# Layer norm, attention, MLP, two windowed-attention layers and final norm per batch

A Trainium2 kernel in raw Bass, and a series of changes to it. Each change is traced through the code, then its result is given.

The kernel records instructions and semaphore waits into five Python queues, one per engine, and `Queue.play` emits them. A setup block loads the weights and tables and folds the scales; a `Fori` then runs one turn for each of 8 batches. In a turn `sync` loads `x_in`, PE computes into eight PSUM banks, and the ScalarE, VectorE and GpSimd queues evacuate, normalise and rotate, ending with a store of `x_out`. Within a turn, order comes from `Tick` waits on counting semaphores and from `free[b]`, which holds the last readers of bank `b`. Between turns, `sync` waits for every event to reach its count, clears the semaphores, and an all-engine barrier follows.

## The inputs

The reference program's inputs, by name, type and shape:

~~~text
L0_attn_x: float32 [8, 512, 128]
L0_attn_Wq: float32 [128, 128]
L0_attn_bq: float32 [128]
L0_attn_Wk: float32 [128, 128]
L0_attn_bk: float32 [128]
L0_attn_Wv: float32 [64, 128]
L0_attn_bv: float32 [64]
L0_attn_Wqv: float32 [512, 128]
L0_attn_bqv: float32 [512]
L0_attn_Ws: float32 [1, 40]
L0_attn_bs: float32 [1]
L0_attn_Wf: float32 [128, 128]
L0_attn_bf: float32 [128]
L0_attn_Wr1: float32 [256, 128]
L0_attn_br1: float32 [256]
L0_attn_Wr2: float32 [128, 256]
L0_attn_br2: float32 [128]
L0_attn_g1: float32 [128]
L0_attn_b1: float32 [128]
L0_attn_g2: float32 [128]
L0_attn_b2: float32 [128]
L0_ffn_wqkv: float32 [2, 128, 1536]
L0_ffn_q_scale: float32 [2, 64]
L0_ffn_k_scale: float32 [2, 64]
L0_ffn_wo: float32 [2, 512, 128]
L0_ffn_ln_g: float32 [2, 128]
L0_ffn_ln_b: float32 [2, 128]
L0_ffn_w1: float32 [2, 128, 682]
L0_ffn_b1: float32 [2, 682]
L0_ffn_w2: float32 [2, 341, 128]
L0_ffn_b2: float32 [2, 128]
~~~

## The kernel

This version passes the check below. Parts that the changes do not touch are left out, as marked.

~~~python
from contextlib import ExitStack
import numpy as np
import concourse.bass as bass
from concourse import mybir
F32 = mybir.dt.float32
BF16 = mybir.dt.bfloat16
ALU = mybir.AluOpType
ACT = mybir.ActivationFunctionType
AX = mybir.AxisListType.X
P = 128
B, S, D = 8, 512, 128
T = S // P
EPS = 1e-5
H, HD = 16, 8
R = 8
QK = 32
RV = R * HD
QUADS = H // 4
VC = 96
SPLIT = 3
NPROD = SPLIT * SPLIT * HD
GUARD = 96
LAYERS = 2
NH, DH = 8, 64
INNER = NH * DH
WIN = 64
PAIRS = NH // 2
HID = 341
HCH = [(0, 128), (128, 128), (256, HID - 256)]
MASKED = -3.0e38
class Event:
    def __init__(self, sem, step=1):
        self.sem, self.step, self.n = sem, step, 0
class Tick:
    def __init__(self, event, n):
        self.event, self.n = event, n
class Queue:
    def __init__(self):
        self.items = []
    def do(self, make, event=None):
        self.items.append((make, event))
        if event is None:
            return None
        event.n += event.step
        return Tick(event, event.n)
    def wait(self, *ticks):
        for t in ticks:
            if t is not None:
                self.items.append((None, t))
    def then(self, make, event):
        t = self.do(make, event)
        self.wait(t)
        return t
    def play(self, eng, turn):
        for make, x in self.items:
            if make is None:
                eng.wait_ge(x.event.sem, x.n)
            else:
                ins = make(eng, turn)
                if x is not None:
                    ins.then_inc(x.sem, x.step)
def build(nc, t, out):
    ctx = ExitStack()
    with ctx:
        def sb(name, shape, dt=F32):
            return ctx.enter_context(nc.sbuf_tensor(name, shape, dt))
        def event(name, step=1):
            ev = Event(ctx.enter_context(nc.semaphore(name)), step)
            events.append(ev)
            return ev
        events = []
        bank = [ctx.enter_context(nc.psum_tensor(f"bank{i}", [P, 512], F32)) for i in range(8)]
        free = [None] * 8
        ident = sb("ident", [P, P])
        identb = sb("identb", [P, P], BF16)
        negm_half = sb("neg_half", [P, 64])
        wq = sb("wq", [P, D]); wk = sb("wk", [P, D]); wv_all = sb("wv_all", [P, VC])
        wf = sb("wf", [P, D]); wr1 = sb("wr1", [P, 2 * D]); wr2 = sb("wr2", [P, 2, D])
        bias_v = sb("bias_v", [P, VC]); bias_f = sb("bias_f", [P, D]); bias_r2 = sb("bias_r2", [P, D])
        cols = sb("cols", [P, 32])
        ws = sb("ws", [P, HD + QK]); bs = sb("bs", [P, 1])
        wqkv = [sb(f"wqkv{l}", [P, 3 * INNER]) for l in range(LAYERS)]
        wo = [sb(f"wo{l}", [P, PAIRS, D]) for l in range(LAYERS)]
        w1 = [sb(f"w1_{l}", [P, 2 * HID]) for l in range(LAYERS)]
        w2 = [sb(f"w2_{l}", [P, 3, D]) for l in range(LAYERS)]
        bias_2 = [sb(f"bias_2_{l}", [P, D]) for l in range(LAYERS)]
        rot = [sb(f"rot{l}", [P, 4, T, DH]) for l in range(LAYERS)]
        mask = sb("mask", [P, 3, 512], BF16)
        x_in = sb("x_in", [P, T, D])
        x_a = sb("x_a", [P, T, D]); x_b = sb("x_b", [P, T, D]); x_mid = sb("x_mid", [P, T, D])
        x_out = sb("x_out", [P, T, D])
        normed = sb("normed", [P, T, D])
        stats = sb("stats", [P, T, 6]); moments = sb("moments", [P, T, 2]); rstd = sb("rstd", [P, T])
        feat = sb("feat", [P, S])
        q32 = sb("q32", [P, S]); k32 = sb("k32", [P, S])
# ... lines 96 to 112 left out
        at = [0]
        def over(*shape):
            n = int(np.prod(shape))
            v = flat[:, at[0]:at[0] + n]
            at[0] += n
            assert at[0] <= 5 * T * S
            names = "abcd"[:len(shape)]
            return v.rearrange(f"p ({' '.join(names)}) -> p {' '.join(names)}",
                               **{c: s for c, s in zip(names, shape)}) if len(shape) > 1 else v
        k_all = over(PAIRS, WIN + S)
        v_odd = over(T, INNER)
        o_all = over(PAIRS, S)
        v_even = sb("v_even", [P, T + 1, INNER])
        q_diag = sb("q_diag", [P, 2, PAIRS, 2, P])
        qn = over(2, INNER); sq = over(2, INNER); t1 = over(INNER)
        q_rot = sb("q_rot", [P, 2, INNER])
        ss = sb("ss", [P, 2, NH]); rn = sb("rn", [P, 2, NH])
        wmax = sb("wmax", [P, 2, PAIRS]); wsum = sb("wsum", [P, 2, PAIRS]); wrec = sb("wrec", [P, 2, PAIRS])
        pw = sb("pw", [P, 2, PAIRS, P]); pt = sb("pt", [P, 2, PAIRS, P])
        gate = sb("gate", [P, 3, S])
        qscr = nc.dram_tensor("parts_scratch", [2, SPLIT, P, S], BF16, kind="Internal").ap()
        pe, act, dve, pool, sp = Queue(), Queue(), Queue(), Queue(), Queue()
        e_const = event("e_const", 16)
        e_load = event("e_setup_load", 16)
        s_dve = event("e_setup_dve")
        s_pool = event("e_setup_pool")
        def load(q, dst, src, ev=e_load):
            return q.do(lambda e, i: e.dma_start(dst, src), ev)
        wqv_tmp = prod[:, :, :, :, :].rearrange("p t h r d -> p (t h r d)")
        bqv_tmp = q32[:, :]
        sv = raw[:, 0, :]
        rot_src = raw[:, 1, :].rearrange("p (c t d) -> p c t d", c=2, t=4)[:, :, :, :]
        tab = probs[:, 4, 0:2, :].rearrange("p a (b t d) -> p (a b) t d", t=T, d=DH)
        scl = probs[:, 4, 2, 0:8 * DH].rearrange("p (l c d) -> p l c d", l=LAYERS, c=4)
        loads = [
            (ident, t["ident"]), (identb, t["identb"]), (mask[:, :, :], t["mask"]),
            (wq, t["WqT"]), (wk, t["WkT"]), (wv_all[:, 0:RV], t["WvT"]), (wqv_tmp, t["WqvT"]),
            (wf, t["WfT"]), (wr1, t["Wr1T"]), (wr2[:, :, :], t["Wr2T"]),
            (bias_v[:, 0:RV], t["bv"].partition_broadcast(P)), (bqv_tmp, t["bqv"].partition_broadcast(P)),
            (bias_f, t["bf"].partition_broadcast(P)), (bias_r2, t["br2"].partition_broadcast(P)),
# ... lines 153 to 155 left out
        ]
        for l in range(LAYERS):
            loads += [
                (wqkv[l], t["wqkv"][l]), (wo[l][:, :, :], t["wo"][l].rearrange("(c p) n -> p c n", p=P)),
# ... lines 160 to 164 left out
            for half in range(2):
                for c, (o, n) in enumerate(HCH):
                    loads.append((cols[0:n, 10 + 8 * l + 3 * half + c:11 + 8 * l + 3 * half + c],
                                  t["fb1"][l, half * HID + o:half * HID + o + n]))
        loads += [(tab[:, c, :, :], t["tables"][c]) for c in range(4)]
        for l in range(LAYERS):
            for which, name in enumerate(("q_scale", "k_scale")):
                loads.append((scl[:, l, 2 * which, :], t[name][l].partition_broadcast(P)))
                for a in range(2):
                    loads.append((scl[:, l, 2 * which + 1, 32 * a:32 * a + 32],
                                  t[name][l, 32 * (1 - a):32 * (2 - a)].partition_broadcast(P)))
        for dst, src in loads:
            load(sp, dst if not hasattr(dst, "name") else dst[:, :], src)
        loaded = Tick(e_load, e_load.n)
        init = [
            (dve, stack["q"][:, :, :], 0.0), (dve, stack["k"][:, :, :], 0.0),
            (pool, v_even[:, :, :], 0.0), (pool, q_diag[:, :, :, :, :], 0.0),
            (pool, negm_half[:, :], -0.5), (pool, wv_all[:, RV:VC], 0.0), (pool, bias_v[:, RV:VC], 0.0),
        ]
        for q, dst, val in init:
            q.then(lambda e, i, dst=dst, val=val: e.memset(dst, val), s_dve if q is dve else s_pool)
        dve.then(lambda e, i: e.memset(stack["k"][GUARD:GUARD + 2, :, :], 1.0), s_dve)
        padded = Tick(s_pool, s_pool.n)
        dve.wait(loaded, padded)
        def fold(src, n, width, part, dst):
            view = src.rearrange("p (g w) -> p g w", w=width)
            tmp = sv[:, 0:n * width].rearrange("p (g w) -> p g w", w=width)
            coef = ws[:, part:part + width].unsqueeze(1).broadcast_to([P, n, width])
            dve.then(lambda e, i: e.tensor_tensor(tmp, view, coef, ALU.mult), s_dve)
            dve.then(lambda e, i: e.tensor_reduce(dst, tmp, AX, ALU.add), s_dve)
# ... lines 195 to 197 left out
        fold(wqv_tmp, H, QK, 0, wv_all[:, o:o + H])
        fold(bqv_tmp, H, QK, 0, bias_v[:, o:o + H])
        for w in (wv_all, bias_v):
            dve.then(lambda e, i, w=w: e.tensor_scalar(w[:, o:o + H], w[:, o:o + H], float(QK) ** -0.5, None,
                                                       ALU.mult), s_dve)
        dve.then(lambda e, i: e.tensor_scalar(bias_v[:, o:o + H], bias_v[:, o:o + H], bs[:, 0:1], None, ALU.add),
                 s_dve)
        for l in range(LAYERS):
            for c in range(4):
                dve.then(lambda e, i, c=c, l=l: e.tensor_tensor(
                    rot[l][:, c, :, :], tab[:, c, :, :], scl[:, l, c, :].unsqueeze(1).broadcast_to([P, T, DH]),
                    ALU.mult), s_dve)
        ready = [Tick(s_dve, s_dve.n), Tick(s_pool, s_pool.n), Tick(e_load, e_load.n)]
        for q in (pe, act, dve, pool, sp):
            q.wait(*ready)
        setup_events = list(events)
        setup = dict(tensor=pe, scalar=act, vector=dve, gpsimd=pool, sync=sp)
        pe, act, dve, pool, sp = Queue(), Queue(), Queue(), Queue(), Queue()
        last_read = {}
        e_x = event("e_x", 16)
        e_pe = {}
        def ev(name, step=1):
            if name not in e_pe:
                e_pe[name] = event(name, step)
            return e_pe[name]
        def take(b):
            if free[b]:
                pe.wait(*free[b])
        def mm(b_out, lhsT, rhs, start, stop, event=None):
            return pe.do(lambda e, i: e.matmul(b_out, lhsT, rhs, start=start, stop=stop,
                                               skip_group_check=True), event)
        def transpose(dst, src, n, event=None):
            return pe.do(lambda e, i: e.transpose(dst, src, ident[0:n, 0:n]), event)
        def A(q, dst, src, fn, event, **kw):
            return q.do(lambda e, i: e.activation(dst, src, fn, **kw), event)
        def tt(q, dst, a, b, op, event=None):
            return q.do(lambda e, i: e.tensor_tensor(dst, a, b, op), event)
        def norm(src, dst, tag, src_ready):
            st, mo, rs = ev(f"{tag}_stats"), ev(f"{tag}_moments"), ev(f"{tag}_rstd")
            dve.wait(src_ready)
            ts = [dve.do(lambda e, i, j=j: e.bn_stats(stats[:, j, :], src[:, j, :]), st) for j in range(T)]
            dve.wait(ts[-1])
            ts = [dve.do(lambda e, i, j=j: e.bn_aggr(moments[:, j, :], stats[:, j, :]), mo) for j in range(T)]
            pool.wait(ts[-1])
            a = pool.then(lambda e, i: e.tensor_scalar(rstd[:, :], moments[:, :, 1], EPS, None, ALU.add), rs)
            a = pool.then(lambda e, i: e.tensor_tensor(rstd[:, :], rstd[:, :], negm_half[:, 0:T], ALU.pow), rs)
            dve.wait(a, ts[-1])
            done = ev(f"{tag}_normed")
            for j in range(T):
                last = dve.do(lambda e, i, j=j: e.tensor_scalar(
                    dst[:, j, :], src[:, j, :], moments[:, j, 0:1], rstd[:, j:j + 1],
                    ALU.subtract, ALU.mult), done)
            return last
        def to_feat(b, src, tag, src_ready):
            pe.wait(src_ready)
            take(b)
            e = ev(f"{tag}_turned")
            for j in range(T):
                last = transpose(bank[b][:, j * P:(j + 1) * P], src[:, j, :], P, e if j == T - 1 else None)
            return last
        sp_x = sp.do(lambda e, i: e.dma_start(x_in[:, :, :], t["x"][i].rearrange("(t p) d -> p t d", p=P)), e_x)
        n1 = norm(x_in, normed, "ln1", sp_x)
        tf = to_feat(0, normed, "ln1", n1)
# ... lines 261 to 263 left out
        free[0] = [xf]
        pe.wait(xf)
        take(1)
        m = mm(bank[1][:, :], wq[:, :], feat[:, :], True, True, ev("qk_proj"))
        dve.wait(m)
        s = float(HD) ** -0.5
# ... lines 270 to 272 left out
        take(2)
        m = mm(bank[2][:, :], wk[:, :], feat[:, :], True, True, ev("qk_proj"))
        dve.wait(m)
        kd = dve.do(lambda e, i: e.tensor_scalar(k32[:, :], bank[2][:, :], cols[:, 1:2], None, ALU.add),
# ... lines 277 to 279 left out
        for j in range(T):
            m = mm(bank[3][:, j * VC:(j + 1) * VC], feat[:, j * P:(j + 1) * P], wv_all[:, :], True, True,
                   ev("v_proj") if j == T - 1 else None)
        dve.wait(m)
        bv = dve.do(lambda e, i: e.tensor_tensor(
            v_tok[:, :, :], bank[3][:, 0:T * VC].rearrange("p (t c) -> p t c", t=T),
            bias_v[:, :].unsqueeze(1).broadcast_to([P, T, VC]), ALU.add), ev("v_biased"))
        free[3] = [bv]
        pool.wait(bv)
        pool.then(lambda e, i: e.tensor_copy(pick_q[:, :, :], v_tok[:, :, RV + R:RV + R + H]), ev("v_ones"))
        pool.then(lambda e, i: e.memset(v_tok[:, :, RV + R:VC], 0.0), ev("v_ones"))
        v_done = pool.then(lambda e, i: e.memset(v_tok[:, :, RV + R:RV + R + 1], 1.0), ev("v_ones"))
        for src, ready_, name, idx in ((q32, qd, "q", 0), (k32, kd, "k", 1)):
            e = ev(f"{name}_split")
# ... lines 294 to 299 left out
            last = dve.then(lambda e_, i, pr=pr: e_.tensor_tensor(pr[:, 2, :], rest[:, :], pr[:, 1, :],
                                                                  ALU.subtract), e)
            sp.wait(last)
            w = sp.do(lambda e_, i, pr=pr, idx=idx: e_.dma_start(
                qscr[idx].rearrange("a p n -> p a n"), pr[:, :, :]), ev(f"{name}_to_scratch", 16))
            sp.wait(w)
            for a in range(SPLIT):
                for c in range(SPLIT):
# ... lines 308 to 317 left out
        S_BANKS, T_BANKS, RAW, SMALL, TOK, MISC = (0, 1), (2, 3), 4, 5, 6, 7
        pe.wait(q_st, k_st)
        e_s, e_m = ev("scores"), ev("row_max")
        e_t, e_p = ev("scores_t"), ev("probs")
# ... lines 322 to 339 left out
        def guard(g):
            pe.wait(max_tick[4 * g + 3])
            take(MISC)
            m = transpose(bank[MISC][0:16, 0:P], rowmax[:, g % 2, :], P, ev("max_turned"))
# ... lines 344 to 352 left out
            free[MISC] = [r]
            sp.wait(r)
            for a in range(2):
                d = sp.do(lambda e, i, g=g, a=a: e.dma_start(
# ... lines 357 to 359 left out
        def scores_t(h):
            g = h // 4
            if h % 4 == 0:
                pe.wait(guard_tick[g, "sent"])
            slot = h % 5
            for j in range(T):
# ... lines 366 to 379 left out
        def values(h0):
            pe.wait(prob_tick[h0 + 1], v_done)
            take(RAW)
            for j in range(T):
# ... lines 384 to 394 left out
        def weights(g):
# ... lines 396 to 406 left out
            free[SMALL] = [r]
            pe.wait(r)
            take(TOK)
            for j in range(T):
# ... lines 411 to 436 left out
        def combine(pair):
            g, half = divmod(pair, 2)
            pe.wait(raw_tick[pair, "out"])
            take(TOK)
            for j in range(T):
# ... lines 442 to 458 left out
        over_read = []
        pe_over = len(act.items)
        for h in range(4):
            scores(h)
# ... lines 463 to 479 left out
        free[0] = [r]
        pe.wait(r)
        take(1)
        for j in range(T):
            m = mm(bank[1][:, j * P:(j + 1) * P], feat[:, j * P:(j + 1) * P], wf[:, :], True, True,
                   ev("wf") if j == T - 1 else None)
        b1v = bank[1][:, :].rearrange("p (t d) -> p t d", t=T)
        row = lambda a: a[:, :].unsqueeze(1).broadcast_to([P, T, D])
# ... lines 488 to 500 left out
        both = dve.then(lambda e_, i: e_.tensor_tensor(x_a[:, :, :], x_a[:, :, :], row(bias_r2), ALU.add), e)
        pe.wait(r)
        for c in range(2):
            take(2 + c)
            m = mm(bank[2 + c][:, :], wr1[:, c * P:(c + 1) * P], feat[:, :], True, True, ev("mlp1"))
            act.wait(m)
            r = A(act, hid[:, c, :], bank[2 + c][:, :], ACT.Relu, ev("relu"), bias=cols[:, 6 + c:7 + c])
            free[2 + c] = [r]
        pe.wait(r)
        take(1)
        for j in range(T):
            for c in range(2):
                m = mm(bank[1][:, j * P:(j + 1) * P], hid[:, c, j * P:(j + 1) * P], wr2[:, c, :], c == 0, c == 1,
                       ev("mlp2") if j == T - 1 and c == 1 else None)
        dve.wait(m)
        r = dve.then(lambda e_, i: e_.tensor_tensor(x_a[:, :, :], x_a[:, :, :], b1v, ALU.add), e)
        free[1] = [r]
        x_done = norm(x_a, x_b, "ln3", r)
        QB, KB, VB, TB, W_BANKS, PTB, OB = 0, 1, 2, 3, (4, 5), 6, 7
        half2 = lambda v: v.rearrange("p (h a d) -> p h a d", a=2, d=DH // 2)
        wt = {}
        zero_pad = ev("k_pad")
        dve.wait(x_done)
        kz = dve.do(lambda e_, i: e_.memset(k_all[:, :, 0:WIN], 0.0), zero_pad)
        def layer(l, x_done):
            L = f"l{l}_"
            x_l, x_n = (x_b, x_mid) if l == 0 else (x_mid, x_out)
            c0 = 8 + 8 * l
            def shifted(b, tag, ready_):
                act.wait(ready_)
                z = act.do(lambda e_, i: e_.memzero(feat[64:P, 0:1]), ev(tag))
                A(act, feat[0:64, :], bank[b][0:64, :], ACT.Copy, ev(tag))
                r = A(act, feat[64:P, 1:S], bank[b][64:P, 0:S - 1], ACT.Copy, ev(tag))
                free[b] = [r]
                return r
            tf = to_feat(0, x_l, L + "x", x_done)
            hf = shifted(0, L + "shift", tf)
            def project(j):
                pe.wait(hf)
                for b in (QB, KB, VB):
                    take(b)
                    m = mm(bank[b][:, :], feat[:, j * P:(j + 1) * P], wqkv[l][:, b * INNER:(b + 1) * INNER],
                           True, True, ev("qkv"))
                    wt[b] = m
                act.wait(wt[QB])
# ... lines 546 to 554 left out
                free[VB] = [vo]
                pool.wait(vo)
                if ("pve", j) in wt:
                    pool.wait(wt["pve", j])
                if ("pve", j + 1) in wt:
                    pool.wait(wt["pve", j + 1])
                pool.then(lambda e_, i, j=j: e_.tensor_copy(v_even[0:64, j, :], v_odd[0:64, j, :]), ev("v_even"))
                wt["ve", j] = pool.then(lambda e_, i, j=j: e_.tensor_copy(v_even[64:P, j + 1, :],
                                                                        v_odd[64:P, j, :]), ev("v_even"))
                dve.wait(s_)
                if "rn" in wt:
                    dve.wait(wt["rn"])
                wt["ss"] = dve.do(lambda e_, i: e_.tensor_reduce(
                    ss[:, :, :], sq[:, :, :].rearrange("p a (h d) -> p a h d", d=DH), AX, ALU.add), ev("sumsq"))
                pool.wait(wt["ss"])
                if "qn" in wt:
                    pool.wait(wt["qn"])
                fs = ss[:, :, :].rearrange("p a h -> p (a h)")
                fr = rn[:, :, :].rearrange("p a h -> p (a h)")
                pool.then(lambda e_, i: e_.tensor_scalar(fr, fs, 1e-24, None, ALU.max), ev("rnorm"))
                r = wt["rn"] = pool.then(lambda e_, i: e_.tensor_tensor(fr, fr, negm_half[:, 0:2 * NH], ALU.pow),
                                       ev("rnorm"))
                dve.wait(r)
                for a, b in ((0, QB), (1, KB)):
                    e_ = ev("rotate")
                    if ("qnr", a) in wt:
                        dve.wait(wt["qnr", a])
                    n_ = dve.then(lambda e2, i, a=a, b=b: e2.tensor_tensor(
                        qn[:, a, :].rearrange("p (h d) -> p h d", d=DH),
                        bank[b][:, :].rearrange("p (h d) -> p h d", d=DH),
                        rn[:, a, :].unsqueeze(2).broadcast_to([P, NH, DH]), ALU.mult), e_)
                    free[b] = [n_]
                    wt["qn"] = n_
                    pool.wait(n_)
                    if ("qt", a) in wt:
                        pool.wait(wt["qt", a])
                    r1 = pool.then(lambda e2, i, a=a, j=j: e2.tensor_tensor(
                        q_rot[:, a, :].rearrange("p (h d) -> p h d", d=DH),
                        qn[:, a, :].rearrange("p (h d) -> p h d", d=DH),
                        rot[l][:, 2 * a, j, :].unsqueeze(1).broadcast_to([P, NH, DH]), ALU.mult), ev("rot_cos"))
                    v, w = half2(qn[:, a, :]), half2(t1[:, :])
                    for u in range(2):
                        sn = rot[l][:, 2 * a + 1, j, 32 * u:32 * u + 32].unsqueeze(1).broadcast_to([P, NH, 32])
                        r2 = dve.do(lambda e2, i, u=u, v=v, w=w, sn=sn: e2.tensor_tensor(
                            w[:, :, u, :], v[:, :, 1 - u, :], sn, ALU.mult), e_)
                    wt["qnr", a] = r1
                    dve.wait(r1, r2)
                    wt["rot", a] = dve.then(lambda e2, i, a=a: e2.tensor_tensor(
                        q_rot[:, a, :], q_rot[:, a, :], t1[:, :], ALU.add), e_)
            def turn(j):
                for a in range(2):
                    pe.wait(wt["rot", a])
                    take(TB)
                    for pr_ in range(PAIRS):
                        m = transpose(bank[TB][:, pr_ * P:(pr_ + 1) * P], q_rot[:, a, pr_ * P:(pr_ + 1) * P], P,
                                      ev("qk_turned") if pr_ == PAIRS - 1 else None)
                    wt["qt", a] = m
                    if a == 0:
# ... lines 613 to 619 left out
                        wt["q ready"] = r
                    else:
                        dve.wait(m)
                        if l or j:
# ... lines 624 to 631 left out
            def window(w):
                j, odd = divmod(w, 2)
                b = W_BANKS[w % 2]
                n = w % 2
                pe.wait(wt["q ready"], wt["k ready"], kz)
                take(b)
                mk = 0 if odd else (2 if w == 0 else 1)
                mm(bank[b][:, :], identb[:, :], mask[:, mk, :], True, False)
                for c in range(PAIRS):
                    keys = k_all[:, c, w * WIN:(w + 2) * WIN]
                    for u in range(1 if odd else 2):
                        kk = keys if odd else keys[:, (1 - u) * WIN:(2 - u) * WIN]
                        oo = bank[b][:, c * P:(c + 1) * P] if odd else bank[b][:, c * P + u * WIN:c * P + (u + 1) * WIN]
                        last = bool(c == PAIRS - 1 and (odd or u == 1))
                        m = mm(oo, q_diag[:, j % 2, c, odd, :], kk, False, last, ev("w_scores") if last else None)
                wt["qd", j % 2] = m
                wt["ksr", j] = m
# ... lines 649 to 670 left out
                r = wt["ws", n] = dve.do(lambda e_, i: e_.reciprocal(wrec[:, n, :], wsum[:, n, :]), ev("w_rec"))
                pool.wait(r)
                r = pool.then(lambda e_, i: e_.tensor_tensor(
                    pw[:, n, :, :], pw[:, n, :, :], wrec[:, n, :].unsqueeze(2).broadcast_to([P, PAIRS, P]),
# ... lines 675 to 677 left out
            def outputs(w):
                j, odd = divmod(w, 2)
                n = w % 2
                pe.wait(wt["p", w])
                take(PTB)
                for c in range(PAIRS):
# ... lines 684 to 692 left out
                free[PTB] = [r]
                pe.wait(r, wt["ve", j])
                take(OB)
                vv = v_odd if odd else v_even
# ... lines 697 to 716 left out
            for j in range(T):
# ... lines 718 to 723 left out
                if j + 1 < T:
                    turn(j + 1)
            take(0)
            for j in range(T):
                pe.wait(wt["o ready", 2 * j + 1])
                for c in range(PAIRS):
                    m = mm(bank[0][:, j * P:(j + 1) * P], o_all[:, c, j * P:(j + 1) * P], wo[l][:, c, :],
                           c == 0, c == PAIRS - 1, ev("wo") if (c, j) == (PAIRS - 1, T - 1) else None)
                wt["o", j] = m
            for j in range(T):
# ... lines 734 to 740 left out
            hf2 = shifted(1, L + "shift2", tf)
            pe.wait(hf2)
            take(2)
            for j in range(T):
                m = transpose(bank[2][:, j * P:(j + 1) * P], feat[:, j * P:(j + 1) * P], P,
                              ev(L + "back") if j == T - 1 else None)
            b2v = bank[2][:, :].rearrange("p (t d) -> p t d", t=T)
            nn = norm(b2v, normed, L + "ln", m)
# ... lines 749 to 754 left out
            r2 = dve.then(lambda e_, i: e_.tensor_tensor(x_a[:, :, :], x_a[:, :, :], row(bias_2[l]), ALU.add), e)
            pe.wait(r)
            for c, (o_, n_) in enumerate(HCH):
                take(4 + c % 2)
                mg = mm(bank[4 + c % 2][0:n_, :], w1[l][:, HID + o_:HID + o_ + n_], feat[:, :], True, True,
                        ev("gate_in"))
                act.wait(mg)
# ... lines 762 to 766 left out
                take(6 + c % 2)
                ma = mm(bank[6 + c % 2][0:n_, :], w1[l][:, o_:o_ + n_], feat[:, :], True, True, ev("up_in"))
                dve.wait(rg, ma)
                if "hid" in wt:
                    dve.wait(wt["hid"])
                rh = wt["gate", c] = dve.do(lambda e_, i, c=c, n_=n_: e_.scalar_tensor_tensor(
                    out=hid[0:n_, c, :], in0=bank[6 + c % 2][0:n_, :], scalar=cols[0:n_, c0 + 2 + c:c0 + 3 + c],
                    in1=gate[0:n_, c, :], op0=ALU.add, op1=ALU.mult), ev("gated"))
                free[6 + c % 2] = [rh]
            pe.wait(rh)
            take(3)
            for j in range(T):
                for c, (o_, n_) in enumerate(HCH):
                    m = mm(bank[3][:, j * P:(j + 1) * P], hid[0:n_, c, j * P:(j + 1) * P], w2[l][0:n_, c, :],
                           c == 0, c == 2, ev("mlp_out") if (j, c) == (T - 1, 2) else None)
            wt["hid"] = m
            dve.wait(m)
            b3v = bank[3][:, :].rearrange("p (t d) -> p t d", t=T)
            x_done = dve.then(lambda e_, i: e_.tensor_tensor(x_n[:, :, :], x_a[:, :, :], b3v, ALU.add), e)
            free[3] = [x_done]
            return x_done
        for l in range(LAYERS):
            x_done = layer(l, x_done)
        r = dve.then(lambda e_, i: e_.tensor_tensor(x_a[:, :, :], x_b[:, :, :], x_out[:, :, :], ALU.add),
                     ev("last_res"))
        e_out = ev("stored", 16)
        r = norm(x_a, x_out, "ln4", r)
        sp.wait(r)
        st = sp.do(lambda e_, i: e_.dma_start(out[i].rearrange("(t p) d -> p t d", p=P), x_out[:, :, :]), e_out)
        loop = dict(tensor=pe, scalar=act, vector=dve, gpsimd=pool, sync=sp)
        def play(queues, turn):
            with nc.Block() as block:
                for name, decorate in dict(tensor=block.tensor, scalar=block.scalar, vector=block.vector,
                                           gpsimd=block.gpsimd, sync=block.sync).items():
                    @decorate
                    def _(eng, name=name):
                        queues[name].play(eng, turn)
                        if name == "sync":
                            for v in events:
                                if v.n and (v in setup_events) == (queues is setup):
                                    eng.wait_ge(v.sem, v.n)
        play(setup, None)
        numbers = sorted(v.sem.num for v in events if v not in setup_events)
        assert numbers == list(range(numbers[0], numbers[-1] + 1))
        with nc.Fori(0, t["x"].shape[0], 1) as i:
            play(loop, i)
            nc.sync.sem_clear(range(numbers[0], numbers[-1] + 1))
            nc.all_engine_barrier()
def kernel(**inputs):
    import ml_dtypes
    import concourse.bacc as bacc
    from concourse.bass_utils import run_bass_kernel_spmd
    v = {k.replace("L0_attn_", "").replace("L0_ffn_", "f:"): np.asarray(a) for k, a in inputs.items()}
    col = lambda a: np.ascontiguousarray(a.reshape(-1, 1))
    rowv = lambda a: np.ascontiguousarray(a.reshape(-1))
    f = np.float32
    half = np.arange(0, DH, 2).astype(f)
    inv = (f(1.0) / (f(10000.0) ** (half / f(DH)))).astype(f)
    pos = np.arange(S).astype(f)
    ang = (pos[:, None] * inv[None, :]).astype(f)
    ang = np.concatenate([ang, ang], -1)
    base = (half + f(0.4 * DH)) / f(1.4 * DH)
    power = (pos - S // 2) / f(WIN // 2)
    sc = (base[None, :] ** power[:, None]).astype(f)
    sc = np.concatenate([sc, sc], -1)
    sign = np.where(np.arange(DH) < DH // 2, f(-1), f(1))[None, :]
    cos, sin = np.cos(ang).astype(f), np.sin(ang).astype(f) * sign
    tables = np.stack([cos * sc * f(8.0), sin * sc * f(8.0), cos / sc, sin / sc]).astype(f)
    tables = np.ascontiguousarray(tables.reshape(4, T, P, DH).transpose(0, 2, 1, 3))
    i = (np.arange(P) % WIN)[:, None]
    jj = np.arange(2 * WIN)[None, :]
    bad = (jj > WIN + i) | (jj < i)
    swap = lambda m: np.concatenate([m[:, WIN:], m[:, :WIN]], 1)
    masks = [bad, swap(bad), swap(bad | (jj < WIN))]
    mask = np.stack([np.tile(np.where(m, f(MASKED), f(0)), (1, PAIRS)) for m in masks], 1)
    arrays = {
        "x": v["x"], "ident": np.eye(P, dtype=f), "identb": np.eye(P).astype(ml_dtypes.bfloat16),
        "mask": np.ascontiguousarray(mask.astype(ml_dtypes.bfloat16)), "tables": tables,
        "WqT": np.ascontiguousarray(v["Wq"].T), "WkT": np.ascontiguousarray(v["Wk"].T),
        "WvT": np.ascontiguousarray(v["Wv"].T), "WqvT": np.ascontiguousarray(v["Wqv"].T),
        "WfT": np.ascontiguousarray(v["Wf"].T), "Wr1T": np.ascontiguousarray(v["Wr1"].T),
        "Wr2T": np.ascontiguousarray(v["Wr2"].T.reshape(2, P, D).transpose(1, 0, 2)),
        "bv": rowv(v["bv"]), "bqv": rowv(v["bqv"]), "bf": rowv(v["bf"]), "br2": rowv(v["br2"]),
        "bq": col(v["bq"]), "bk": col(v["bk"]), "g1": col(v["g1"]), "b1": col(v["b1"]),
        "g2": col(v["g2"]), "b2": col(v["b2"]), "br1": np.ascontiguousarray(v["br1"].reshape(2, P).T),
        "Ws": rowv(v["Ws"]), "bs": v["bs"],
        "wqkv": v["f:wqkv"], "wo": v["f:wo"], "w1": v["f:w1"], "w2": v["f:w2"],
        "fb2": v["f:b2"].reshape(LAYERS, D), "fb1": v["f:b1"].reshape(LAYERS, 2 * HID, 1),
        "ln_g": v["f:ln_g"].reshape(LAYERS, D, 1), "ln_b": v["f:ln_b"].reshape(LAYERS, D, 1),
        "q_scale": v["f:q_scale"].reshape(LAYERS, DH), "k_scale": v["f:k_scale"].reshape(LAYERS, DH),
    }
    arrays = {"in_" + k: np.ascontiguousarray(a) for k, a in arrays.items()}
    nc = bacc.Bacc("TRN2", target_bir_lowering=False, num_devices=1)
    tensors = {k[3:]: nc.dram_tensor(k, list(a.shape), mybir.dt.from_np(a.dtype), kind="ExternalInput").ap()
               for k, a in arrays.items()}
    out = nc.dram_tensor("out_0", list(v["x"].shape), F32, kind="ExternalOutput").ap()
    build(nc, tensors, out)
    r = run_bass_kernel_spmd(nc, [arrays], core_ids=[0])
    return r.results[0]["out_0"]
~~~

## The check

Each version is built for the chip and then run in the instruction-level simulator with its race detector on. The run must end, and the outputs must be finite and agree with the reference within bounds. A version can fail by a data race (a PSUM bank conflict among them), a semaphore race, a deadlock, NaN or inf, wrong values, a read of memory that it has not written, or a refusal by the build. The simulator fills memory that was never written with NaN and refuses most reads of bytes that still belong to an earlier tile.

## Change 1, to the kernel above

~~~diff
--- before.py
+++ after.py
@@ -30,10 +30,10 @@
 MASKED = -3.0e38
 class Event:
     def __init__(self, sem, step=1):
-        self.sem, self.step, self.n = sem, step, 0
+        self.sem, self.step, self.n, self.credit = sem, step, 0, 0
 class Tick:
-    def __init__(self, event, n):
-        self.event, self.n = event, n
+    def __init__(self, event, n, before=False):
+        self.event, self.n, self.before = event, n, before
 class Queue:
     def __init__(self):
         self.items = []
@@ -46,6 +46,8 @@
     def wait(self, *ticks):
         for t in ticks:
             if t is not None:
+                if t.before:
+                    t.event.credit = 1
                 self.items.append((None, t))
     def then(self, make, event):
         t = self.do(make, event)
@@ -54,7 +56,9 @@
     def play(self, eng, turn):
         for make, x in self.items:
             if make is None:
-                eng.wait_ge(x.event.sem, x.n)
+                ev = x.event
+                base = ev.n * ev.credit + x.n - (ev.n if x.before else 0)
+                eng.wait_ge(ev.sem, base if turn is None else turn * ev.n + base)
             else:
                 ins = make(eng, turn)
                 if x is not None:
@@ -134,6 +138,7 @@
         pe, act, dve, pool, sp = Queue(), Queue(), Queue(), Queue(), Queue()
         e_const = event("e_const", 16)
         e_load = event("e_setup_load", 16)
+        e_init = event("e_init")
         s_dve = event("e_setup_dve")
         s_pool = event("e_setup_pool")
         def load(q, dst, src, ev=e_load):
@@ -220,8 +225,16 @@
             if name not in e_pe:
                 e_pe[name] = event(name, step)
             return e_pe[name]
+        first_use = []
+        class Before:
+            pass
         def take(b):
-            if free[b]:
+            if free[b] is None:
+                slot = len(pe.items)
+                pe.items.append(None)
+                first_use.append((slot, b))
+                free[b] = "open"
+            elif free[b] != "open":
                 pe.wait(*free[b])
         def mm(b_out, lhsT, rhs, start, stop, event=None):
             return pe.do(lambda e, i: e.matmul(b_out, lhsT, rhs, start=start, stop=stop,
@@ -790,28 +803,36 @@
         r = dve.then(lambda e_, i: e_.tensor_tensor(x_a[:, :, :], x_b[:, :, :], x_out[:, :, :], ALU.add),
                      ev("last_res"))
         e_out = ev("stored", 16)
+        stored_before = Tick(e_out, 16, True)
+        dve.wait(stored_before)
         r = norm(x_a, x_out, "ln4", r)
         sp.wait(r)
         st = sp.do(lambda e_, i: e_.dma_start(out[i].rearrange("(t p) d -> p t d", p=P), x_out[:, :, :]), e_out)
+        for slot, b in first_use:
+            tk = free[b][0]
+            tk.event.credit = 1
+            pe.items[slot] = (None, Tick(tk.event, tk.n, True))
+        turn_over = Tick(r.event, r.n, True)
+        r.event.credit = 1
+        for q in (pe, act, dve, pool, sp):
+            q.items.insert(0, (None, turn_over))
         loop = dict(tensor=pe, scalar=act, vector=dve, gpsimd=pool, sync=sp)
-        def play(queues, turn):
-            with nc.Block() as block:
-                for name, decorate in dict(tensor=block.tensor, scalar=block.scalar, vector=block.vector,
-                                           gpsimd=block.gpsimd, sync=block.sync).items():
-                    @decorate
-                    def _(eng, name=name):
-                        queues[name].play(eng, turn)
-                        if name == "sync":
-                            for v in events:
-                                if v.n and (v in setup_events) == (queues is setup):
-                                    eng.wait_ge(v.sem, v.n)
-        play(setup, None)
-        numbers = sorted(v.sem.num for v in events if v not in setup_events)
-        assert numbers == list(range(numbers[0], numbers[-1] + 1))
-        with nc.Fori(0, t["x"].shape[0], 1) as i:
-            play(loop, i)
-            nc.sync.sem_clear(range(numbers[0], numbers[-1] + 1))
-            nc.all_engine_barrier()
+        block = ctx.enter_context(nc.Block())
+        engines = dict(tensor=block.tensor, scalar=block.scalar, vector=block.vector, gpsimd=block.gpsimd,
+                       sync=block.sync)
+        n_batches = t["x"].shape[0]
+        for name, decorate in engines.items():
+            @decorate
+            def _(eng, name=name):
+                if name == "sync":
+                    for v in events:
+                        if v.credit:
+                            eng.sem_inc(v.sem, v.n)
+                setup[name].play(eng, None)
+                with eng.Fori(0, n_batches, 1) as i:
+                    loop[name].play(eng, i)
+                if name == "sync":
+                    eng.wait_ge(e_out.sem, 16 * (n_batches + 1))
 def kernel(**inputs):
     import ml_dtypes
     import concourse.bacc as bacc
~~~

The change replaces the per-turn blocks, semaphore clear and barrier with a single block in which each engine loops by itself, semaphores keep counting, and waits add `turn * ev.n` and a credit. Two things are to be checked: whether every threshold in `play` equals the count its semaphore holds when the awaited work is done, and whether each turn's store has read `x_out` before the next turn first writes it.

`do` adds `event.step` to `event.n` once per recorded instruction, and each turn issues that instruction once with `then_inc`, so every turn adds exactly `ev.n`. An ordinary tick asks for `turn * ev.n + x.n`, raised by `ev.n` where `sync` added that credit at start-up. A credited `before` tick asks for `turn * ev.n + x.n`, so the credit plays the turn before turn 0. `stored_before` asks for 16 + 16 * `turn`: the credit plus one store per earlier turn. The last wait, 16 * 9 = 144, is the credit plus eight stores. `turn_over`, the first item of every queue, asks for 4 + 4 * `turn` on `ln4_normed`, so no engine starts a turn before the previous turn's last norm, on which only the store follows.

Layer 1's add into `x_n` writes `x_out` first, ahead of `dve.wait(stored_before)`. It stands behind `dve.wait(src_ready)` on this turn's `x_in` load, which `sync` issues after the previous store. Both DMAs have 128 outermost rows and use 16 DMA engines. The Trainium skill's DMA page says that, within one engine's queue, a completed later descriptor implies that earlier ones have finished reading. All 16 `e_x` increments therefore place the store's reads before that add.

Verdict: it passes the check.

Result: the version passed the check.

## Change 2, on top of change 1

~~~diff
--- before.py
+++ after.py
@@ -215,7 +215,6 @@
         ready = [Tick(s_dve, s_dve.n), Tick(s_pool, s_pool.n), Tick(e_load, e_load.n)]
         for q in (pe, act, dve, pool, sp):
             q.wait(*ready)
-        setup_events = list(events)
         setup = dict(tensor=pe, scalar=act, vector=dve, gpsimd=pool, sync=sp)
         pe, act, dve, pool, sp = Queue(), Queue(), Queue(), Queue(), Queue()
         last_read = {}
@@ -585,7 +584,7 @@
                 fs = ss[:, :, :].rearrange("p a h -> p (a h)")
                 fr = rn[:, :, :].rearrange("p a h -> p (a h)")
                 pool.then(lambda e_, i: e_.tensor_scalar(fr, fs, 1e-24, None, ALU.max), ev("rnorm"))
-                r = wt["rn"] = pool.then(lambda e_, i: e_.tensor_tensor(fr, fr, negm_half[:, 0:2 * NH], ALU.pow),
+                r = wt["rn"] = pool.do(lambda e_, i: e_.tensor_tensor(fr, fr, negm_half[:, 0:2 * NH], ALU.pow),
                                        ev("rnorm"))
                 dve.wait(r)
                 for a, b in ((0, QB), (1, KB)):
@@ -601,7 +600,7 @@
                     pool.wait(n_)
                     if ("qt", a) in wt:
                         pool.wait(wt["qt", a])
-                    r1 = pool.then(lambda e2, i, a=a, j=j: e2.tensor_tensor(
+                    r1 = pool.do(lambda e2, i, a=a, j=j: e2.tensor_tensor(
                         q_rot[:, a, :].rearrange("p (h d) -> p h d", d=DH),
                         qn[:, a, :].rearrange("p (h d) -> p h d", d=DH),
                         rot[l][:, 2 * a, j, :].unsqueeze(1).broadcast_to([P, NH, DH]), ALU.mult), ev("rot_cos"))
~~~

The change drops the unused list `setup_events` and issues the `ALU.pow` on `rn` and the cosine product into `q_rot` with `pool.do`, so `pool` no longer waits for them itself. Two things are to be checked: whether every later access to `rn` is ordered after the pow by another wait, and whether every later access to `q_rot` and `qn` is ordered after the `rot_cos` product.

The max on `rn` is still a `pool.then`, so the pow starts on finished values. `dve.wait(r)` holds the products that read `rn[:, a, :]` until the pow has landed. On `pool`, the next item after the pow is `pool.wait(n_)` for `a` = 0, and `n_` is the first of those products. The next write of `rn`, the max of a later `project`, stands behind that wait and behind the `a` = 1 `pool.wait(n_)`. The pow and both readers are finished by then.

`dve.wait(r1, r2)` stands directly before the add on `q_rot[:, a, :]`, and that add's tick `wt["rot", a]` gates the PE transposes. The two cosine products write different halves of `q_rot`. A later product into the same half stands behind `pool.wait(wt["ss"])`, a reduction that `dve` reaches only after its `dve.wait(r1, r2)`. `qn[:, a, :]` is rewritten by `dve` behind that same `dve.wait(r1, r2)`. Each access keeps a wait on another queue.

Verdict: it passes the check.

Result: the version passed the check.

## Change 3, on top of change 2

~~~diff
--- before.py
+++ after.py
@@ -584,7 +584,7 @@
                 fs = ss[:, :, :].rearrange("p a h -> p (a h)")
                 fr = rn[:, :, :].rearrange("p a h -> p (a h)")
                 pool.then(lambda e_, i: e_.tensor_scalar(fr, fs, 1e-24, None, ALU.max), ev("rnorm"))
-                r = wt["rn"] = pool.do(lambda e_, i: e_.tensor_tensor(fr, fr, negm_half[:, 0:2 * NH], ALU.pow),
+                r = wt["rn"] = pool.then(lambda e_, i: e_.tensor_tensor(fr, fr, negm_half[:, 0:2 * NH], ALU.pow),
                                        ev("rnorm"))
                 dve.wait(r)
                 for a, b in ((0, QB), (1, KB)):
~~~

The change issues the `ALU.pow` on `rn` with `pool.then` again, so `pool` waits on `rnorm` before going on, while the cosine product stays on `pool.do`. Two things are to be checked: whether the added `rnorm` wait can be met by work `pool` has already issued, and whether `dve` adds into `q_rot` only after the `rot_cos` product has landed.

`pool.then` records the pow with `ev("rnorm")` and, directly behind it, a wait on the tick that `do` returned. The max and the pow each add 1 to `rnorm`, and the tick holds the count after the pow. The pow reads `rn`, finished by the max's own wait, and `negm_half`, filled in setup. No wait on another engine stands between the pow and its own wait. The count is reached by an instruction already issued, so `pool` moves on when the pow completes.

The cosine product's `pool.do` carries an event, so it returns `Tick(event, event.n)` as `r1`. `dve.wait(r1, r2)` is recorded immediately before the add into `q_rot[:, a, :]`. Each next product stands behind a `pool.wait(n_)` whose `n_` comes on `dve` after the previous `dve.wait(r1, r2)`. Only one `rot_cos` increment is therefore outstanding at a time, and no later product can fill the count. The add meets a finished product.

Verdict: it passes the check.

Result: the version passed the check.

## Change 4, on top of change 1

~~~diff
--- before.py
+++ after.py
@@ -215,7 +215,6 @@
         ready = [Tick(s_dve, s_dve.n), Tick(s_pool, s_pool.n), Tick(e_load, e_load.n)]
         for q in (pe, act, dve, pool, sp):
             q.wait(*ready)
-        setup_events = list(events)
         setup = dict(tensor=pe, scalar=act, vector=dve, gpsimd=pool, sync=sp)
         pe, act, dve, pool, sp = Queue(), Queue(), Queue(), Queue(), Queue()
         last_read = {}
@@ -253,7 +252,7 @@
             ts = [dve.do(lambda e, i, j=j: e.bn_aggr(moments[:, j, :], stats[:, j, :]), mo) for j in range(T)]
             pool.wait(ts[-1])
             a = pool.then(lambda e, i: e.tensor_scalar(rstd[:, :], moments[:, :, 1], EPS, None, ALU.add), rs)
-            a = pool.then(lambda e, i: e.tensor_tensor(rstd[:, :], rstd[:, :], negm_half[:, 0:T], ALU.pow), rs)
+            a = pool.do(lambda e, i: e.tensor_tensor(rstd[:, :], rstd[:, :], negm_half[:, 0:T], ALU.pow), rs)
             dve.wait(a, ts[-1])
             done = ev(f"{tag}_normed")
             for j in range(T):
~~~

The change deletes the unused `setup_events` and issues the `ALU.pow` on `rstd` in `norm` with `pool.do`, so `pool` no longer waits for it. Two things are to be checked: whether `dve` reads `rstd` only after the pow has landed, and whether the next `norm`, in this turn or the following one, writes `rstd` from `pool` only after that pow and its readers have finished.

`do` with an event returns the pow's tick, so `a` is its count on the `rstd` event, and `dve.wait(a, ts[-1])` stands before the four `tensor_scalar` instructions that read `rstd[:, j:j + 1]`. The preceding `EPS` add keeps its `pool.then`, so the pow reads finished values. The reads on `dve` start after the pow has landed.

A later `norm` writes `rstd` only after `pool.wait(ts[-1])`, a wait on its last `bn_aggr`. That instruction is on `dve` behind the earlier norm's `dve.wait(a, ts[-1])`, so the pow is finished. It is also behind the four readers, and the Trainium skill's PSUM page gives VectorE's queue as strict FIFO. Four `bn_stats` with a `dve.wait` on the last of them lie between as well.

Across turns, `turn_over` is the first item of every queue. It asks for 4 + 4 * `turn` on `ln4_normed`: the credit of 4 plus all four readers of each earlier turn. `pool` cannot reach the next `rstd` write before that.

Verdict: it passes the check.

Result: the version passed the check.

## Change 5, on top of change 1

~~~diff
--- before.py
+++ after.py
@@ -46,8 +46,6 @@
     def wait(self, *ticks):
         for t in ticks:
             if t is not None:
-                if t.before:
-                    t.event.credit = 1
                 self.items.append((None, t))
     def then(self, make, event):
         t = self.do(make, event)
@@ -215,7 +213,6 @@
         ready = [Tick(s_dve, s_dve.n), Tick(s_pool, s_pool.n), Tick(e_load, e_load.n)]
         for q in (pe, act, dve, pool, sp):
             q.wait(*ready)
-        setup_events = list(events)
         setup = dict(tensor=pe, scalar=act, vector=dve, gpsimd=pool, sync=sp)
         pe, act, dve, pool, sp = Queue(), Queue(), Queue(), Queue(), Queue()
         last_read = {}
~~~

The change removes from `Queue.wait` the lines that set `credit` for a tick marked `before`, and deletes the unused `setup_events`. Two things are to be checked: whether the threshold of `dve.wait(stored_before)` still stands for the previous turn's store on every turn, and whether `e_out` receives the `16 * (n_batches + 1)` that `sync` waits for at the end.

`stored_before` is `Tick(e_out, 16, True)`, and `dve.wait(stored_before)` goes through `Queue.wait`, the only place that set the credit of `e_out`. The other two assignments serve the events in `first_use` and `r.event`, which is `ln4_normed`. With credit 0 the threshold is 16 * 0 + 16 - 16 = 0, plus 16 * `turn`. Turn `t` waits for 16 * `t`, which the stores of turns 0 to `t` - 1 supply, so this wait still stands for the previous turn's store and all turns run through.

At start-up `sync` executes `eng.sem_inc(v.sem, v.n)` only where `v.credit` is nonzero, so `e_out` begins at 0. Its one source after that is the store at the end of each turn, 16 per turn. Eight batches give 8 * 16 = 128. After its loop `sync` waits for `16 * (n_batches + 1)` = 144. All eight stores have been issued and completed, and no other queue increments `e_out`. The missing 16 can never arrive, so `sync` never leaves the block and the run cannot end.

Verdict: it deadlocks.

Result: the version deadlocked.

~~~text
DeadlockException: Deadlock detected!
simulate(): machine quiescent with 5 timeline(s) still parked — deadlock:
  The program has branches, so an instruction said to be still to come may never run.
  Core 0: SP is stuck at I-4124 (UnconditionalBranch, just after kernel.py:807): stored (Sem213) is 128 and must be >= 144. Everything found on this core that adds to it has run; SP I-4116 (DMACopy, kernel.py:807) is the last in program order.
  Core 0: PE is stuck at I-4128 (EventSemaphore): barrier_Pool_Activation_PE_DVE_SP_release (Sem97) is 0 and must be >= 1. PL I-4135 (EventSemaphore) would add 4, but comes 1 instruction after I-4134, where PL is stuck.
[cut]
~~~
